# A change to a kernel

A Trainium2 kernel in raw Bass. Each change is traced through the code before it is run; then its result is given, and at the end why.

## The inputs

From the reference program:

~~~python
kernel_name = 'mk_gnn_preln_d1_gnn_r8_cac31f'
_drawn_inputs = setup_inputs
def setup_inputs(seed: int=0):
    np.random.seed(seed)
    _w = jnp.asarray
    def _rec_inputs():
        import jax
        import jax.numpy as jnp
        _gk = jax.random.key(seed)
        x = -0.0003713 + 1 * jax.random.normal(jax.random.fold_in(_gk, 1), (6250, 128), jnp.float32)
        _s = jax.random.randint(jax.random.fold_in(_gk, 2), (50000,), 0, 6250, jnp.int32)
        _d = jax.random.randint(jax.random.fold_in(_gk, 3), (50000,), 0, 6250, jnp.int32)
        _loop = jnp.arange(6250, dtype=jnp.int32)
        src = jnp.concatenate([_s, _d, _loop])
        dst = jnp.concatenate([_d, _s, _loop])
        _o = jnp.argsort(dst, stable=True)
        src = src[_o]
        dst = dst[_o]
        edge_type_8 = jax.random.randint(jax.random.fold_in(_gk, 12), (106250,), 0, 8, jnp.int32)
        return (x, src, dst, edge_type_8)
    x, src, dst, edge_type_8 = _rec_inputs()
    def _L0_gnn_setup():
        import jax, jax.numpy as jnp
        import numpy as np
        N_NODES = 12500
        N_EDGES = 75000
        DIM = 128
        NUM_RELS = 8
        key = jax.random.key(seed)
        k_x, k_ei, k_et, k_w, k_root = jax.random.split(key, 5)
        x = jax.random.normal(k_x, (N_NODES, DIM), dtype=jnp.float32)
        edge_index = jax.random.randint(k_ei, (2, N_EDGES), 0, N_NODES, dtype=jnp.int64)
        edge_type = jax.random.randint(k_et, (N_EDGES,), 0, NUM_RELS, dtype=jnp.int64)
        W = jax.random.normal(k_w, (NUM_RELS, DIM, DIM), dtype=jnp.float32) * 0.05
        W_root = jax.random.normal(k_root, (DIM, DIM), dtype=jnp.float32) * 0.05
        bias = jnp.zeros((DIM,), dtype=jnp.float32)
        return {'x': x, 'W': W, 'W_root': W_root, 'bias': bias, 'edge_index': edge_index, 'edge_type': edge_type}
    _L0_gnn_all = _L0_gnn_setup()
    _L0_gnn_in = {k: v for k, v in _L0_gnn_all.items() if k in ('W', 'W_root', 'bias')}
    del _L0_gnn_all
    return {'x': x, 'src': src, 'dst': dst, 'edge_type_8': edge_type_8, 'L0_gnn_W': _L0_gnn_in['W'], 'L0_gnn_W_root': _L0_gnn_in['W_root'], 'L0_gnn_bias': _L0_gnn_in['bias']}
def setup_inputs(seed=0):
    import zlib
    import numpy as np
    out = dict(_drawn_inputs(seed))
    spreads = {'L0_gnn_bias': (0.0, 0.1)}
    factors = {}
    for name, (base, spread) in spreads.items():
        noise = np.random.default_rng([zlib.crc32(name.encode()), seed]).standard_normal(out[name].shape)
        drawn = base * np.exp(spread * noise) if base else spread * noise
        out[name] = jnp.asarray(drawn.astype(out[name].dtype))
    for name, factor in factors.items():
        out[name] = (out[name] * factor).astype(out[name].dtype)
    return out
~~~

## The kernel

This version passes the check below. Parts that the changes do not touch are left out, as marked.

~~~python
from contextlib import ExitStack
from math import ceil, floor, sqrt
import numpy as np
import concourse.bass as bass
from concourse import mybir
P = 128
F = 128
R = 8
N = 6250
E = 106250
WHOLE = 48
SPARE = 5
RAW = P + SPARE
TILES = WHOLE + ceil((E - WHOLE * P) / RAW)
GT = 3
GROUPS = 5
IT = GT * GROUPS
BLK = 116
ITERS = ceil(TILES / IT)
BLOCKS = ceil(N / BLK)
LAG = 2
GALL = ceil(TILES / GT)
ENDG = (ITERS - 1) * GROUPS
TAILB = range(BLOCKS - LAG - 2, BLOCKS)
ENDB = TAILB[0]
ENDI = ITERS - 2
EARLY = ENDI * GROUPS
# ... lines 28 to 36 left out
RING = 5
LIVE = 4
SEG = BLK * R
RC = 126
RG = RC // GT
CHUNKS = ceil(TILES / RC)
# ... lines 43 to 56 left out
WINDOWS = [window(j) for j in range(GT)]
WINN = WINDOWS[-1][1]
WIN = WINN * R
OHW = max(b - a for a, b in WINDOWS) * R
SPAN = RING * BLK
TRASH = ceil(BLOCKS * SEG / P) * P
INV_STEPS = 3
# ... lines 64 to 69 left out
ZERO_CUTS = (0, 200, LIVE * BLK, SPAN + WINN)
# ... lines 71 to 74 left out
LOOPS = 16
SLOTS = 32
ABOVE = 4096.0
LOOP_FLAG = 1024.0
# ... lines 79 to 88 left out
def rgcn(nc, x, src, dst, etype, w, w_root, bias, out):
# ... lines 90 to 93 left out
    with ExitStack() as ctx:
        def sb(name, shape, dt=f32):
            return ctx.enter_context(nc.sbuf_tensor(name, shape, dt))
        def pb(name, shape, dt=f32):
            return ctx.enter_context(nc.psum_tensor(name, shape, dt))
        def sem(name):
            return ctx.enter_context(nc.semaphore(name))
        x_all = sb("x_all", [P, BLOCKS, F])
# ... lines 102 to 132 left out
        top = sb("top", [RC, CHUNKS, SLOTS])
        words_i = sb("words_i", [P, 2 * RC], i32)
        key_i = sb("key_i", [P, 2 * RC], i32)
# ... lines 136 to 143 stand in the diff
        onehot = sb("onehot", [P, IT, OHW])
        loophot = sb("loophot", [GT * SLOTS, GROUPS, WIN], bf16)
        loop_far = sb("loop_far", [GT * SLOTS, WIN])
        ring = sb("ring", [P, 2, R, SPAN + WINN])
        blk = sb("blk", [P, R, BLK])
# ... lines 149 to 152 left out
        h_own = sb("h_own", [P, F])
        hT = sb("hT", [P, BLK])
        tail_hT = sb("tail_hT", [P, len(TAILB), BLK])
# ... lines 156 to 162 stand in the diff
        ident = sb("ident", [P, P])
        ones = sb("ones", [P, P])
        ones_bf = sb("ones_bf", [P, P], bf16)
        flags_bf = sb("flags_bf", [GT * SLOTS, P], bf16)
        iota = sb("iota", [P, WIN])
        zeros = sb("zeros", [P, SEG])
# ... lines 169 to 176 stand in the diff
        row_bad = sb("row_bad", [RC, 4, CHUNKS])
        row_ok = sb("row_ok", [RC, CHUNKS])
        row_gap = sb("row_gap", [RC, 4, CHUNKS])
# ... lines 180 to 201 left out
        acc = pb("acc", [P, GROUPS, 2, 256])
        fin = pb("fin", [P, 2, 512])
        zp = pb("zp", [P, 512])
# ... lines 205 to 211 stand in the diff
        pads, ident_made, iota_made, laps_made, low_made, rows_made = (
            sem("pads"), sem("ident_made"), sem("iota_made"), sem("laps_made"), sem("low_made"), sem("rows_made"))
        eps_made, ones_made, zeros_made, ring_cleared, top_made = (
            sem("eps_made"), sem("ones_made"), sem("zeros_made"), sem("ring_cleared"), sem("top_made"))
        table_loaded = sem("table_loaded")
        stats_done, aggr_done, std_ready, rstd_done, norm_ready = (
            sem("stats_done"), sem("aggr_done"), sem("std_ready"), sem("rstd_done"), sem("norm_ready"))
        h_ready, h_stored = sem("h_ready"), sem("h_stored")
# ... lines 220 to 224 left out
        src0_i, base_ready, minus_base_ready = sem("src0_i"), sem("base_ready"), sem("minus_base_ready")
        laps_ready, at_ready, near_step = sem("laps_ready"), sem("at_ready"), sem("near_step")
# ... lines 227 to 231 left out
        onehot_ready, loop_far_ready, loophot_ready = sem("onehot_ready"), sem("loop_far_ready"), sem("loophot_ready")
        gathered = [sem(f"gathered{j}") for j in range(2 * IT)]
        group_summed, group_added = sem("group_summed"), sem("group_added")
        passed = sem("passed")
        fold_done, summed, slot_clear = sem("fold_done"), sem("summed"), sem("slot_clear")
        own_T, own_sb, own_part_made, blk_made = sem("own_T"), sem("own_sb"), sem("own_part_made"), sem("blk_made")
        cnt_T, cnt_sb, inv_step = sem("cnt_T"), sem("cnt_sb"), sem("inv_step")
        z_low, z_root, z_high = sem("z_low"), sem("z_root"), sem("z_high")
        term_added, y_ready, stored = sem("term_added"), sem("y_ready"), sem("stored")
# ... lines 241 to 246 stand in the diff
        g_idx_ready, g_gathered, g_keys, g_spread = sem("g_idx_ready"), sem("g_gathered"), sem("g_keys"), sem("g_spread")
        g_eq_ready, g_summed, g_put_ready, g_put_written = (
            sem("g_eq_ready"), sem("g_summed"), sem("g_put_ready"), sem("g_put_written"))
        g_in, g_sums_in, g_means, g_T = sem("g_in"), sem("g_sums_in"), sem("g_means"), sem("g_T")
        g_own, g_own_T, g_own_sb, g_means_sb, g_z, g_y, g_stored = (
            sem("g_own"), sem("g_own_T"), sem("g_own_sb"), sem("g_means_sb"), sem("g_z"), sem("g_y"), sem("g_stored"))
# ... lines 253 to 272 left out
        def terms_before(b):
            return (ADDS - 1) * b
# ... lines 275 to 284 left out
        leadT = acc_flat[0:RC, 1024:1024 + CHUNKS]
        baseT = acc_flat[:, 2048:2048 + CHUNKS * RG]
        fin_flat = fin[:, :, :].rearrange("p a w -> p (a w)")
        lapsT = fin_flat[0:1, 0:GALL]
        src0T = zp[:, 0:WHOLE]
        wordsT = acc_flat[:, 1536:1536 + 2 * RC]
        loopsT = acc_flat[0:GT * SLOTS, 0:2 * RG]
# ... lines 292 to 298 stand in the diff
            def rows_of(v, t, rows, chunks, w, step=RAW):
                ap = [[step, rows], [1, w]] if chunks is None else [[step, rows], [RC * step, chunks], [1, w]]
                return bass.AP(v.tensor, start_of(t), ap)
            def chunks(a, v):
# ... lines 303 to 305 left out
                sp.dma_start(e_rows_i[:, a, 1:CHUNKS - 1, 0:w], rows_of(v, RC, RC, CHUNKS - 2, w)).then_inc(done, 16)
# ... lines 307 to 387 left out
        def _(pool):
            nc.gpsimd.memset(ident[:, :], 0.0).then_inc(ident_made, 1)
            pool.wait_ge(ident_made, 1)
            nc.gpsimd.affine_select(out=ident[:, :], in_=ident[:, :], compare_op=ALU.not_equal, fill=1.0,
                                    base=0, pattern=[[-1, P]], channel_multiplier=1).then_inc(ident_made, 1)
            for a, v in ((0, 0), (1, PAD_DST), (2, PAD_TYPE)):
                nc.gpsimd.memset(e_rows_i[:, a, CHUNKS - 1, :], v).then_inc(pads, 1)
            nc.gpsimd.memset(x_all[:, LC, :], 0.0).then_inc(pads, 1)
            for nodes in (x_all, h_all):
                nc.gpsimd.memset(nodes[:, BLOCKS - 1, :], 0.0).then_inc(pads, 1)
            nc.gpsimd.iota(iota[:, :], [[1, WIN]], base=0, channel_multiplier=0,
                           allow_small_or_imprecise_dtypes=True).then_inc(iota_made, 1)
            nc.gpsimd.iota(laps_at[:, :], [[1, 1]], base=SPAN, channel_multiplier=SPAN,
# ... lines 401 to 409 stand in the diff
            pool.wait_ge(src0_i, 1)
# ... lines 411 to 426 left out
            with pool.If(general):
                nc.gpsimd.memset(g_low[:, :], 1.0).then_inc(g_const, 1)
                pool.wait_ge(g_const, 1)
                nc.gpsimd.affine_select(out=g_low[:, :], in_=g_low[:, :], compare_op=ALU.is_gt, fill=0.0,
                                        base=0, pattern=[[-1, P]], channel_multiplier=1).then_inc(g_const, 1)
# ... lines 432 to 434 left out
                with pool.Fori(0, RAW_TILES) as t:
# ... lines 436 to 442 left out
                    nc.gpsimd.indirect_dma_start(
                        out=sums, out_offset=bass.IndirectOffsetOnAxis(ap=g_put[:, :], axis=0),
                        in_=g_v[:, :], in_offset=None, compute_op=ALU.add).then_inc(g_added, 16)
        @block.scalar
        def _(act):
# ... lines 448 to 453 stand in the diff
                nc.scalar.activation(std[:, at], mv[:, at, 1], ACT.Sqrt, bias=eps[:, :]).then_inc(std_ready, 1)
            def tile_deviations(q):
                at = slice(q * GT, (q + 1) * GT)
                act.wait_ge(t_aggr_done, q + 1)
                nc.scalar.activation(t_std[:, at], t_mv[:, at, 1], ACT.Sqrt, bias=eps[:, :]).then_inc(t_std_ready, 1)
            def typed_offsets(c):
                nc.scalar.activation(e_rows[:, 2, c, 0:RAW], e_rows_i[:, 2, c, 0:RAW], ACT.Identity,
                                     bias=minus_base[:, c:c + 1], scale=float(WINN)).then_inc(type_conv, 1)
            deviations(0)
            for k in range(NORM_STEPS):
# ... lines 464 to 471 left out
                act.wait_ge(norm_ready, k + 1)
# ... lines 473 to 484 stand in the diff
                c0, n = PARTS[part]
# ... lines 486 to 496 left out
            def tile_h(q):
                act.wait_ge(t_norm_ready, q + 1)
                for t in range(q * GT, (q + 1) * GT):
                    nc.scalar.activation(hg[:, slot_of(t), :], hg[:, slot_of(t), :], ACT.Relu, bias=t_nmr[:, t:t + 1],
                                         scale=t_rstd[:, t:t + 1]).then_inc(t_h_ready, 1)
# ... lines 502 to 536 left out
            def iteration(i):
                b = block_of(i, LAG)
                slot = ring_slot(b) if b is not None else None
                for q in range(GROUPS):
# ... lines 541 to 554 left out
                    if b is not None:
                        if q == 3:
                            own_to_sbuf(b)
                        if q == 4:
                            counts_to_sbuf(b)
                            clear(b, slot, 1)
                            clear(b, slot, 0)
                    if part_at(i, q, 3, 2) is not None:
                        words_to_sbuf(part_at(i, q, 3, 2))
                    if static(i, STATICS - 2) and q == 2:
                        act.wait_ge(tail_T, 1)
                        nc.scalar.activation(tail_hT[:, :, :].rearrange("p b n -> p (b n)"), tailT,
# ... lines 567 to 579 stand in the diff
            act.wait_ge(flag_ready, 1)
            general = act.value_load(flag[0:1, 0:1], min_val=0, max_val=1)
            with act.If(general):
                def block_h(b, n):
# ... lines 584 to 592 left out
                    for r in range(R):
                        at = (r % (R // 2)) * BLK
                        nc.scalar.activation(blk[:, r, 0:n], fin[:, r // (R // 2), at:at + n], ACT.Copy).then_inc(g_means_sb, 1)
                block_h(0, BLK)
                with act.Fori(1, BLOCKS - 1) as b:
                    block_h(b, BLK)
                block_h(BLOCKS - 1, LASTN)
        @block.vector
# ... lines 601 to 607 stand in the diff
            nc.vector.tensor_copy(src_i[:, 0:WHOLE], src0T).then_inc(src0_i, 1)
            def moments(k):
                dve.wait_ge(x_in[k], 16 * (len(REST_CUTS) if k == NORM_STEPS - 1 else 1))
                for c in range(NORM_CUTS[k], NORM_CUTS[k + 1]):
                    last = nc.vector.bn_stats(stats[:, c, :], x_all[:, c, :])
                last.then_inc(stats_done, 1)
# ... lines 614 to 616 left out
                for c in range(NORM_CUTS[k], NORM_CUTS[k + 1]):
                    last = nc.vector.bn_aggr(mv[:, c, :], stats[:, c, :])
# ... lines 619 to 626 left out
            def tile_moments(q):
                for t in range(q * GT, (q + 1) * GT):
                    dve.wait_ge(gathered[t], 16)
                    last = nc.vector.bn_stats(t_stats[:, t, :], hg[:, slot_of(t), :])
                last.then_inc(t_stats_done, 1)
                dve.wait_ge(t_stats_done, q + 1)
                for t in range(q * GT, (q + 1) * GT):
                    last = nc.vector.bn_aggr(t_mv[:, t, :], t_stats[:, t, :])
# ... lines 635 to 651 left out
            def first_ranks():
                dve.wait_ge(rows_made, 1)
                nc.vector.tensor_scalar(off1[:, :], row_at[:, :], WHOLE - 0.5, 1000.0, ALU.is_lt, ALU.mult).then_inc(off_step, 1)
                nc.vector.tensor_scalar(off2[:, :], row_at[:, :], TILES - 1.5, 1000.0, ALU.is_gt, ALU.mult).then_inc(off_step, 1)
                dve.wait_ge(off_step, 2)
                nc.vector.scalar_tensor_tensor(out=off[:, :], in0=off1[:, :], scalar=1.0, in1=off2[:, :],
                                               op0=ALU.add, op1=ALU.add).then_inc(off_step, 1)
                dve.wait_ge(off_step, 3)
                nc.vector.tensor_tensor(rank_from[:, :], dst_of[:, :, 0], off[:, :], ALU.subtract).then_inc(off_step, 1)
                dve.wait_ge(off_step, 4)
# ... lines 662 to 668 stand in the diff
                return instruction.then_inc(prep_step, 1)
            def prep_done():
# ... lines 671 to 700 left out
            def spare_into_hole(part, k):
# ... lines 702 to 706 left out
                last = nc.vector.tensor_tensor(words[:, 0:n, 0:P], words[:, 0:n, 0:P], fill[:, k % 2, 0:n, :], ALU.add)
# ... lines 708 to 790 left out
            dve.wait_ge(key_ready, 1)
            dve.wait_ge(loop_key_ready, 1)
# ... lines 793 to 809 stand in the diff
                    rows, cols = slice(p0 // GROUPS, (p1 - 1) // GROUPS + 1), slice(p0 % GROUPS, (p1 - 1) % GROUPS + 1)
                    span = lambda v: v.rearrange("p (i q) -> p i q", q=cols.stop - cols.start)
                    last = nc.vector.scalar_tensor_tensor(out=at_i[:, rows, cols], in0=span(lapsT[:, p0 - 2:p1 - 2]),
                                                          scalar=-float(SPAN), in1=span(near[0:1, p0 - 2:p1 - 2]),
# ... lines 814 to 820 stand in the diff
                dve.load(at, at_i[0:1, bass.ds(i, 1), q0:q1].rearrange("p a q -> p (a q)"))
                return q0 * [None] + [dve.snap(reg, donate=True, min_val=0, max_val=SPAN - 1) for reg in at]
            def onehots(i, q, n, between):
                g = i * GROUPS + q
                if isinstance(g, int) and g in PART_GROUPS:
                    dve.wait_ge(key_ready, PART_GROUPS.index(g) + 1)
                    dve.wait_ge(loop_key_ready, PART_GROUPS.index(g) + 1)
                for j in range(n):
                    t = q * GT + j
                    a, e = WINDOWS[j]
                    nc.vector.tensor_scalar(onehot[:, t, 0:(e - a) * R].rearrange("p (r n) -> p r n", r=R), by_node[:, :, a:e],
                                            key_f[:, bass.ds(i * IT + t, 1)], None,
                                            ALU.is_equal).then_inc(onehot_ready, 1)
                    if between:
                        between.pop(0)()
            def add_group(g, q, place, cleared_slots=None):
                at = bass.ds(place, WINN)
                if cleared_slots is not None:
                    dve.wait_ge(slot_clear, cleared_slots)
                if not static(g):
                    dve.wait_ge(group_added, g)
                dve.wait_ge(group_summed, g + 1)
                nc.vector.tensor_tensor(ring[:, :, :, at], ring[:, :, :, at],
                                        acc[:, q, :, :].rearrange("p a (r n) -> p a r n", r=R),
                                        ALU.add).then_inc(group_added, 1)
# ... lines 846 to 862 left out
            def make_block(b):
                slot = bass.ds((b % RING) * BLK, BLK)
                dve.wait_ge(own_T, b + 1)
                for half, z_done in ((0, z_low), (1, z_high)):
                    rs = slice(half * (R // 2), (half + 1) * (R // 2))
# ... lines 868 to 893 left out
            def add_terms(b, terms):
                x_b = x_all[0:BLK, bass.ds(b, 1), :].rearrange("p a f -> p (a f)")
                def term(k):
                    def step():
# ... lines 898 to 917 left out
            def iteration(i):
                b, done = block_of(i, LAG), block_of(i, LAG + 1)
                at = None if static(i) else places_of(i)
                for q in range(GROUPS):
# ... lines 922 to 936 left out
                    if static(i):
                        if q == 0:
                            windows_in_ring()
                        if q == 1:
# ... lines 941 to 947 stand in the diff
                        finish_sums(b, min(i * GROUPS, GALL) if isinstance(i, int) else i * GROUPS)
# ... lines 949 to 1008 left out
            def rows_in_order():
                checked(nc.vector.tensor_scalar(row_bad[:, 0, :], row_gap[:, 0, :], from_node[:, 0:1], None, ALU.is_lt))
                checked(nc.vector.tensor_scalar(row_bad[:, 1, :], row_gap[:, 1, :], to_node[:, 0:1], None, ALU.is_ge))
# ... lines 1012 to 1014 left out
                checked(nc.vector.tensor_tensor(row_bad[:, :, :], row_bad[:, :, :],
# ... lines 1016 to 1023 stand in the diff
                checks_done()
            def whole_order():
                n = len(PARTS)
                limits = [(k * n, (k + 1) * n, limit, cmp) for k, (limit, cmp) in enumerate(
                    ((0.5, ALU.is_gt), (-1.5, ALU.is_lt), (0.5, ALU.is_gt), (-0.5, ALU.is_lt)))]
                limits.append((C1, C1 + 1, 0.5, ALU.is_gt))
                limits += [(C1 + 1 + c, C1 + 2 + c, limit, ALU.is_gt if op == ALU.max else ALU.is_lt)
                           for c, (values, op, limit) in enumerate(PLACE_LIMITS)]
                for c, e, limit, cmp in limits:
                    last = nc.vector.tensor_scalar(bad[:, c:e], ext[:, c:e], limit, None, cmp)
# ... lines 1034 to 1036 left out
            def add_tail_roots():
                x_tail = x_all[0:BLK, TAILB[0]:, :].rearrange("p b f -> p (b f)")
                dve.wait_ge(tail_root, 1)
                nc.vector.tensor_tensor(x_tail, tail_roots, x_tail, ALU.add).then_inc(tail_root_added, 1)
            def parts_ready():
                dve.wait_ge(key_ready, len(PARTS))
                dve.wait_ge(loop_key_ready, len(PARTS))
# ... lines 1044 to 1064 stand in the diff
                nc.vector.tensor_scalar(tail_unflag[:, at, :], tail_cntT[k], LOOP_FLAG / 2, 1.0 - LOOP_FLAG, ALU.is_ge,
                                        ALU.mult).then_inc(tail_inv_step, 1)
                dve.wait_ge(tail_inv_step, INV_STEPS * k + 1)
                nc.vector.scalar_tensor_tensor(out=tail_cnt1[:, at, :], in0=tail_cntT[k], scalar=1.0, in1=tail_unflag[:, at, :],
                                               op0=ALU.max, op1=ALU.add).then_inc(tail_inv_step, 1)
                dve.wait_ge(tail_inv_step, INV_STEPS * k + 2)
# ... lines 1071 to 1096 stand in the diff
                onehots(ENDI, 0, GT, inverse_counts(b0 - 1))
                add_group(EARLY - 2, 3, at[0])
                onehots(ENDI, 1, GT, add_terms(b0 - 1, range(0, 3)))
                add_group(EARLY - 1, 4, at[1])
                finish_sums(b0, EARLY)
                finish_sums(b1, EARLY)
                in_turn(add_terms(b0 - 1, range(3, ADDS)))
                make_last_block(b0)
# ... lines 1105 to 1117 stand in the diff
                dve.wait_ge(bad_sum, 1)
                nc.vector.tensor_scalar(flag[:, :], badT, 1.0, None, ALU.min).then_inc(flag_ready, 1)
# ... lines 1120 to 1132 stand in the diff
            general = dve.value_load(flag[0:1, 0:1], min_val=0, max_val=1)
            with dve.If(general):
# ... lines 1135 to 1138 left out
                chained(nc.vector.memset(g_h[:, F:VW], 0.0), 1)
# ... lines 1140 to 1177 left out
                def block_means(b, n, first_step):
# ... lines 1179 to 1183 left out
                    for r in range(R):
                        last = nc.vector.tensor_scalar(g_s[0:n, r, 0:F], g_s[0:n, r, 0:F], g_c[0:n, r:r + 1], None, ALU.mult)
# ... lines 1186 to 1194 left out
        def _(pe):
# ... lines 1196 to 1229 left out
            def sums_of(i, q, n):
                g = i * GROUPS + q
                if not static(i):
                    pe.wait_ge(group_added, g - GROUPS + 1)
                both = acc[:, q, :, :].rearrange("p a (r n) -> p a r n", r=R)
                for j in range(n):
                    t = q * GT + j
                    a, e = WINDOWS[j]
                    hot = onehot[:, t, 0:(e - a) * R]
                    pe.wait_ge(onehot_ready, i * IT + t + 1)
                    slot = slot_of(i * IT + t)
                    if from_x(i, q):
                        pe.wait_ge(t_h_ready, i * IT + t + 1)
                    else:
                        pe.wait_ge(gathered[slot], 16 * uses_to(i * IT + t))
                    nc.tensor.matmul(both[:, 0, :, a:e], hg[:, slot, :], hot.rearrange("p (r n) -> p r n", r=R),
                                     start=(j == 0), stop=(j == n - 1), skip_group_check=True)
                    halves = hot.bitcast(bf16).rearrange("p (r n h) -> p r n h", r=R, h=2)[:, :, :, 1]
                    nc.tensor.matmul(both[:, 1, :, a:e], ones_bf[:, :], halves,
                                     start=False, stop=False, skip_group_check=True)
                pe.wait_ge(loophot_ready, g + 1)
                nc.tensor.matmul(acc[:, q, 1, :], flags_bf[:, :], loophot[:, q, :],
                                 start=False, stop=True, skip_group_check=True).then_inc(group_summed, 1)
# ... lines 1253 to 1265 left out
            def relations(b, r0, r1, done):
                if r0 == 0 and done is None:
                    pe.wait_ge(blk_made, 2 * b + 2)
                if not static(b) and r0 == R // 2:
                    pe.wait_ge(y_ready, b)
                for r in range(r0, r1):
                    at = (r % (R // 2)) * F
                    last = nc.tensor.matmul(fin[0:BLK, r // (R // 2), at:at + F], blk[:, r, :], w_sb[:, r, :],
                                            start=True, stop=True)
                if done is not None:
                    last.then_inc(done, 1)
# ... lines 1277 to 1325 left out
            def tail_transposes():
                pe.wait_ge(group_added, (STATICS - 2) * GROUPS - 1)
                for k, b in enumerate(TAILB):
                    last = nc.tensor.transpose(tailT[:, k * BLK:(k + 1) * BLK], h_all[0:BLK, b, :], ident[0:BLK, 0:BLK])
                last.then_inc(tail_T, 1)
            def tail_products():
                pe.wait_ge(group_added, (STATICS - 1) * GROUPS - 1)
                for k, b in enumerate(TAILB):
                    to = tail_roots[:, k * F:(k + 1) * F]
                    nc.tensor.matmul(to, tail_hT[:, k, :], wr_sb[:, :], start=True, stop=False)
                    last = nc.tensor.matmul(to, ones[0:1, 0:BLK], bias_sb[:, :], start=False, stop=True)
                last.then_inc(tail_root, 1)
            def tail_counts(k, b, n):
                pe.wait_ge(summed, b + n)
                for j in range(n):
                    at = ((b + j) % RING) * BLK
                    for r in range(R):
# ... lines 1343 to 1353 stand in the diff
                root_of(b0 - 1)
# ... lines 1355 to 1365 stand in the diff
                pe.wait_ge(group_added, EARLY + 3)
                nc.tensor.matmul(badT, bad1[:, :], ones[:, 0:1], start=True, stop=True).then_inc(bad_sum, 1)
                sums_of(ITERS - 1, 0, GT)
# ... lines 1369 to 1376 stand in the diff
            with pe.If(general):
                with pe.Fori(0, RAW_TILES) as t:
                    pe.wait_ge(g_keys, t + 1)
                    nc.tensor.matmul(fin[:, 0, 0:P], g_key[:, :], ident[:, :], start=True, stop=True).then_inc(g_spread, 1)
                    pe.wait_ge(g_eq_ready, t + 1)
                    pe.wait_ge(g_gathered, 16 * (t + 1))
                    nc.tensor.matmul(fin[:, 1, 0:VW], g_eq[:, :], g_h[:, :], start=True, stop=True).then_inc(g_summed, 1)
                def block_out(b, n):
# ... lines 1385 to 1387 left out
                    for r in range(R):
                        at = (r % (R // 2)) * BLK
                        last = nc.tensor.transpose(fin[:, r // (R // 2), at:at + n], g_s[0:n, r, 0:F], ident[0:n, 0:n])
# ... lines 1391 to 1413 left out
~~~

## The check

Each version is built for the chip and then run in the instruction-level simulator with its race detector on. The run must end, and the outputs must be finite and agree with the reference within bounds. A version can fail by a data race, a semaphore race, a deadlock, NaN or inf, wrong values, a read of memory that it has not written, or a refusal by the build. The simulator fills memory that was never written with NaN and refuses most reads of bytes that still belong to an earlier tile.

## Change 1, to the kernel above

~~~diff
--- before.py
+++ after.py
@@ -136,8 +136,8 @@
         src_i = sb("src_i", [P, CHUNKS * RC], i32)
         key_f = sb("key_f", [P, CHUNKS * RC])
         loop_key = sb("loop_key", [GT * SLOTS, CHUNKS * RG])
-        base = sb("base", [P, CHUNKS * RG])
-        near = sb("near", [P, GALL])
+        base = sb("base", [P, max(CHUNKS * RG, ITERS * GROUPS)])
+        near = sb("near", [P, ITERS * GROUPS])
         laps = sb("laps", [P, GALL])
         at_i = sb("at_i", [1, ITERS, PLACES], i32)
         hg = sb("hg", [P, 2 * IT, F])
@@ -156,7 +156,7 @@
         tail_unflag = sb("tail_unflag", [BLK, len(TAILB), R])
         tail_cnt1 = sb("tail_cnt1", [BLK, len(TAILB), R])
         tail_inv = sb("tail_inv", [BLK, len(TAILB), R])
-        even = sb("even", [BLK, F])
+        tail_term = sb("tail_term", [BLK, R, F])
         w_sb = sb("w_sb", [P, R, F])
         wr_sb = sb("wr_sb", [P, F])
         bias_sb = sb("bias_sb", [1, F])
@@ -169,8 +169,8 @@
         eps = sb("eps", [P, 1])
         hole = sb("hole", [P, 1])
         laps_at = sb("laps_at", [P, 1])
-        low = sb("low", [P, ITERS * GROUPS])
-        dev = sb("dev", [P, GALL])
+        low = sb("low", [P, ITERS])
+        dev = sb("dev", [P, ITERS * GROUPS])
         in_group = sb("in_group", [RC, GT])
         from_node = sb("from_node", [RC, 1])
         to_node = sb("to_node", [RC, 1])
@@ -205,7 +205,6 @@
         own_part = fin[:, 0, 0:R // 2 * BLK].rearrange("p (r n) -> p r n", r=R // 2)
         cntT = zp[0:BLK, P:P + R]
         ownT = zp[:, 256:256 + BLK]
-        tail_own = zp[:, 0:R // 2 * BLK].rearrange("p (r n) -> p r n", r=R // 2)
         src0_in, consts_in = sem("src0_in"), sem("consts_in")
         edges_in = [sem("src_in"), sem("dst_in"), sem("type_in")]
         x_in = [sem(f"x_in{c}") for c in range(NORM_STEPS)]
@@ -241,6 +240,7 @@
         tail_T, tail_hT_ready, tail_root, tail_root_added, tail_cnt_T, tail_inv_step = (
             sem("tail_T"), sem("tail_hT_ready"), sem("tail_root"), sem("tail_root_added"), sem("tail_cnt_T"),
             sem("tail_inv_step"))
+        tail_terms_made, tail_z = sem("tail_terms_made"), sem("tail_z")
         check_step, bad_ready, bad_sum, flag_ready = sem("check_step"), sem("bad_ready"), sem("bad_sum"), sem("flag_ready")
         g_zeroed, g_added, g_step, g_const = sem("g_zeroed"), sem("g_added"), sem("g_step"), sem("g_const")
         g_edges, g_padded = sem("g_edges"), sem("g_padded")
@@ -292,7 +292,10 @@
         badT = acc_flat[0:1, 1024:1025]
         tailT = acc_flat[:, 1536:1536 + len(TAILB) * BLK]
         tail_roots = acc_flat[0:BLK, 1536:1536 + len(TAILB) * F]
+        tail_zs = [zp[0:BLK, k * F:(k + 1) * F] for k in range(len(TAILB))]
+        tail_by_dve = [R // 2 if b == BLOCKS - 1 else R for b in TAILB]
         tail_cntT = [acc_flat[0:BLK, at:at + n * R].rearrange("p (b r) -> p b r", r=R) for at, n in ((2048, 2), (1536, 1), (2048, 1))]
+        by_iteration = lambda v: v[:, 0:ITERS * GROUPS].rearrange("p (i q) -> p i q", q=GROUPS)
         heads_of = ident[0:RC, 0:RC].rearrange("p (g j) -> p g j", j=GT)
         @block.sync
         def _(sp):
@@ -401,9 +404,8 @@
                            allow_small_or_imprecise_dtypes=True).then_inc(laps_made, 1)
             nc.gpsimd.iota(row_at[:, :], [[RC, CHUNKS]], base=0, channel_multiplier=1,
                            allow_small_or_imprecise_dtypes=True).then_inc(rows_made, 1)
-            nc.gpsimd.iota(low[:, :], [[BLK, ITERS], [0, GROUPS]], base=-BLK, channel_multiplier=0,
+            nc.gpsimd.iota(low[:, :], [[BLK, ITERS]], base=-BLK, channel_multiplier=0,
                            allow_small_or_imprecise_dtypes=True).then_inc(low_made, 1)
-            nc.gpsimd.memset(zeros[:, :], 0.0).then_inc(zeros_made, 1)
             nc.gpsimd.memset(ones[:, :], 1.0).then_inc(ones_made, 1)
             nc.gpsimd.memset(ones_bf[:, :], 1.0).then_inc(ones_made, 1)
             nc.gpsimd.memset(flags_bf[:, :], LOOP_FLAG).then_inc(ones_made, 1)
@@ -448,6 +450,14 @@
             act.wait_ge(eps_made, 1)
             nc.scalar.activation(std[:, 0:1], eps[:, :], ACT.Sqrt).then_inc(table_loaded, 1)
             act.wait_ge(table_loaded, 1)
+            nc.scalar.activation(zeros[:, :], eps[:, :].to_broadcast([P, SEG]), ACT.Copy, scale=0.0).then_inc(zeros_made, 1)
+            act.wait_ge(zeros_made, 1)
+            def clear_columns(step):
+                at = slice(ZERO_CUTS[step], ZERO_CUTS[step + 1])
+                for a in range(2):
+                    nc.scalar.activation(ring[:, a, :, at], zeros[:, 0:at.stop - at.start].unsqueeze(1)
+                                         .to_broadcast([P, R, at.stop - at.start]), ACT.Copy).then_inc(ring_cleared, 1)
+            clear_columns(0)
             def deviations(k):
                 at = slice(NORM_CUTS[k], NORM_CUTS[k + 1])
                 act.wait_ge(aggr_done, k + 1)
@@ -473,12 +483,6 @@
                 for c in range(NORM_CUTS[k], NORM_CUTS[k + 1]):
                     nc.scalar.activation(h_all[:, c, :], x_all[:, c, :], ACT.Relu, bias=nmr[:, c:c + 1],
                                          scale=rstd[:, c:c + 1]).then_inc(h_ready, 1)
-            def clear_columns(step):
-                at = slice(ZERO_CUTS[step], ZERO_CUTS[step + 1])
-                for a in range(2):
-                    nc.scalar.activation(ring[:, a, :, at], zeros[:, 0:at.stop - at.start].unsqueeze(1)
-                                         .to_broadcast([P, R, at.stop - at.start]), ACT.Copy).then_inc(ring_cleared, 1)
-            act.wait_ge(zeros_made, 1)
             clear_columns(1)
             act.wait_ge(src0_i, 1)
             def words_to_sbuf(part):
@@ -567,13 +571,30 @@
                                              ACT.Copy).then_inc(tail_hT_ready, 1)
                     if part_at(i, q, 3, 4) is not None:
                         keys_to_float(part_at(i, q, 3, 4))
+            def tail_terms(b, inverses):
+                k = b - ENDB
+                act.wait_ge(tail_inv_step, INV_STEPS * inverses)
+                if k:
+                    act.wait_ge(tail_z, k)
+                for half, z_done in ((0, z_low), (1, z_high))[:tail_by_dve[k] // (R // 2)]:
+                    act.wait_ge(z_done, b + 1)
+                    for r in range(half * (R // 2), (half + 1) * (R // 2)):
+                        at = (r % (R // 2)) * F
+                        last = nc.scalar.activation(tail_term[:, r, :], fin[0:BLK, half, at:at + F], ACT.Copy,
+                                                    scale=tail_inv[:, k, r:r + 1])
+                    last.then_inc(tail_terms_made, 1)
             def end():
+                b0, b1, b2, b3 = TAILB
                 loop_onehot(EARLY + 1, 1)
                 loop_onehot(EARLY + 2, 2)
+                tail_terms(b0, 1)
                 loop_onehot(EARLY + 3, 3)
+                tail_terms(b1, 1)
                 loop_onehot(EARLY + 4, 4)
                 for q in range(2):
                     loop_onehot(ENDG + q, q)
+                tail_terms(b2, 2)
+                tail_terms(b3, 3)
             def all_sources():
                 act.wait_ge(src_ready, len(PARTS))
             run_iterations(act, iteration, end, all_sources)
@@ -601,7 +622,6 @@
         def _(dve):
             nc.vector.memset(eps[:, :], EPS).then_inc(eps_made, 1)
             nc.vector.memset(hole[:, :], HOLE).then_inc(eps_made, 1)
-            nc.vector.memset(ring[:, :, :, ZERO_CUTS[0]:ZERO_CUTS[1]], 0.0).then_inc(ring_cleared, 1)
             dve.wait_ge(src0_in, 16)
             nc.vector.tensor_copy(src0_rows[:, :], src0_rows_i[:, :]).then_inc(src0_f, 1)
             dve.wait_ge(src0_T, 1)
@@ -662,7 +682,7 @@
             def group_bases():
                 dve.wait_ge(base_T, 2)
                 nc.vector.tensor_scalar(minus_base[:, :], leadT, -1.0, None, ALU.mult).then_inc(minus_base_ready, 1)
-                nc.vector.tensor_copy(base[:, :], baseT).then_inc(base_ready, 1)
+                nc.vector.tensor_copy(base[:, 0:CHUNKS * RG], baseT).then_inc(base_ready, 1)
             steps = [0]
             def counted(instruction):
                 steps[0] += 1
@@ -793,17 +813,18 @@
             def windows_in_ring():
                 dve.wait_ge(low_made, 1)
                 dve.wait_ge(base_ready, 1)
-                nc.vector.tensor_tensor(dev[:, :], base[:, 0:GALL], low[:, 0:GALL], ALU.subtract).then_inc(near_step, 1)
+                low_of = low[:, :].unsqueeze(2).to_broadcast([P, ITERS, GROUPS])
+                nc.vector.tensor_tensor(by_iteration(dev), by_iteration(base), low_of, ALU.subtract).then_inc(near_step, 1)
                 dve.wait_ge(near_step, 1)
                 nc.vector.tensor_scalar(near[:, :], dev[:, :], 0.0, float(LIVE * BLK - WINN), ALU.max,
                                         ALU.min).then_inc(near_step, 1)
                 dve.wait_ge(near_step, 2)
                 nc.vector.tensor_scalar(near[:, EARLY:], near[:, EARLY:], float(BLK), None, ALU.max).then_inc(near_step, 1)
                 dve.wait_ge(near_step, 3)
-                nc.vector.tensor_tensor(near[:, :], near[:, :], low[:, 0:GALL], ALU.add).then_inc(near_step, 1)
+                nc.vector.tensor_tensor(by_iteration(near), by_iteration(near), low_of, ALU.add).then_inc(near_step, 1)
                 dve.wait_ge(laps_made, 1)
                 dve.wait_ge(near_step, 4)
-                nc.vector.tensor_scalar(laps[:, :], near[:, :], laps_at[:, 0:1], None, ALU.is_ge).then_inc(laps_ready, 1)
+                nc.vector.tensor_scalar(laps[:, :], near[:, 0:GALL], laps_at[:, 0:1], None, ALU.is_ge).then_inc(laps_ready, 1)
             def places():
                 dve.wait_ge(laps_T, 1)
                 for p0, p1 in ((2, GROUPS), (GROUPS, (ITERS - 1) * GROUPS), ((ITERS - 1) * GROUPS, GALL + 2)):
@@ -814,7 +835,7 @@
                                                           op0=ALU.mult, op1=ALU.add)
                 last.then_inc(at_ready, 1)
                 dve.wait_ge(at_ready, 1)
-                dve.wait_ge(ring_cleared, 3)
+                dve.wait_ge(ring_cleared, 4)
             by_node = iota[:, :].rearrange("p (r n) -> p r n", r=R)
             def places_of(i, q0=0, q1=GROUPS):
                 at = [dve.alloc_register(f"at{i if isinstance(i, int) else 'loop'}_{q}") for q in range(q0, q1)]
@@ -941,7 +962,7 @@
                             places()
                             at = places_of(i, 2)
                     if static(i, 2) and q == 2:
-                        dve.wait_ge(ring_cleared, 5)
+                        dve.wait_ge(ring_cleared, 6)
                     if not isinstance(g, int) or g >= 2:
                         add_group(g - 2, (q - 2) % GROUPS, at[q], 2 * (done + 1) if q == 2 and done is not None else None)
                     if q == 1 and b is not None:
@@ -1016,8 +1037,8 @@
                                                 row_ok[:, :].unsqueeze(1).to_broadcast([RC, 4, CHUNKS]), ALU.mult))
                 checks_done()
                 checked(nc.vector.tensor_reduce(ext[0:RC, C1:C1 + 1], row_bad[:, :, :], AX.XY, ALU.max))
-            PLACE_LIMITS = ((dev[:, :], ALU.max, LIVE * BLK - WINN + 0.5), (dev[:, :], ALU.min, -0.5),
-                            (dev[:, EARLY:], ALU.min, BLK - 0.5), (base[:, 0:1], ALU.max, 0.5))
+            PLACE_LIMITS = ((dev[:, 0:GALL], ALU.max, LIVE * BLK - WINN + 0.5), (dev[:, 0:GALL], ALU.min, -0.5),
+                            (dev[:, EARLY:GALL], ALU.min, BLK - 0.5), (base[:, 0:1], ALU.max, 0.5))
             def places_in_order():
                 for c, (values, op, limit) in enumerate(PLACE_LIMITS):
                     checked(nc.vector.tensor_reduce(ext[:, C1 + 1 + c:C1 + 2 + c], values, AX.X, op))
@@ -1044,21 +1065,22 @@
             def in_turn(steps):
                 for step in steps:
                     step()
-            def make_last_block(b):
+            def make_last_half(b, half):
                 slot = slice((b % RING) * BLK, (b % RING) * BLK + BLK)
                 h_b = tail_hT[:, b - ENDB, :].unsqueeze(1).to_broadcast([P, R // 2, BLK])
-                dve.wait_ge(summed, b + 1)
-                dve.wait_ge(y_ready, b)
-                if b == ENDB:
-                    dve.wait_ge(tail_hT_ready, 1)
-                for half, z_done in ((0, z_low), (1, z_high)):
-                    rs = slice(half * (R // 2), (half + 1) * (R // 2))
-                    dve.wait_ge(blk_made, 2 * b + half)
-                    nc.vector.scalar_tensor_tensor(out=tail_own, in0=ring[:, 1, rs, slot], scalar=LOOP_FLAG / 2, in1=h_b,
-                                                   op0=ALU.is_ge, op1=ALU.mult).then_inc(own_part_made, 1)
-                    dve.wait_ge(z_done, b)
-                    dve.wait_ge(own_part_made, 2 * b + half + 1)
-                    nc.vector.tensor_tensor(blk[:, rs, :], ring[:, 0, rs, slot], tail_own, ALU.add).then_inc(blk_made, 1)
+                rs = slice(half * (R // 2), (half + 1) * (R // 2))
+                if half == 0:
+                    dve.wait_ge(summed, b + 1)
+                    if b == ENDB:
+                        dve.wait_ge(tail_hT_ready, 1)
+                dve.wait_ge((z_low, z_high)[half], b)
+                nc.vector.scalar_tensor_tensor(out=blk[:, rs, :], in0=ring[:, 1, rs, slot], scalar=LOOP_FLAG / 2, in1=h_b,
+                                               op0=ALU.is_ge, op1=ALU.mult).then_inc(own_part_made, 1)
+                dve.wait_ge(own_part_made, 2 * b + half + 1)
+                nc.vector.tensor_tensor(blk[:, rs, :], ring[:, 0, rs, slot], blk[:, rs, :], ALU.add).then_inc(blk_made, 1)
+            def make_last_block(b):
+                make_last_half(b, 0)
+                make_last_half(b, 1)
             def last_inverses(k, b, n):
                 at = slice(b - ENDB, b - ENDB + n)
                 dve.wait_ge(tail_cnt_T, k + 1)
@@ -1071,26 +1093,22 @@
                 nc.vector.reciprocal(tail_inv[:, at, :], tail_cnt1[:, at, :]).then_inc(tail_inv_step, 1)
                 dve.wait_ge(tail_inv_step, INV_STEPS * (k + 1))
             def add_last_terms(b):
-                x_b = x_all[0:BLK, b, :]
-                dve.wait_ge(z_low, b + 1)
-                if b == ENDB:
+                k = b - ENDB
+                if k == 0:
                     dve.wait_ge(tail_root_added, 1)
-                for r in range(R):
-                    z = fin[0:BLK, r // (R // 2), (r % (R // 2)) * F:(r % (R // 2) + 1) * F]
-                    by = tail_inv[:, b - ENDB, r:r + 1]
-                    if r == R // 2:
-                        dve.wait_ge(z_high, b + 1)
-                    if r == 0:
-                        dve.wait_ge(y_ready, b)
-                        nc.vector.tensor_scalar(even[:, :], z, by, None, ALU.mult).then_inc(term_added, 1)
-                    else:
-                        to = x_b if r % 2 else even[:, :]
-                        if r > 1:
-                            dve.wait_ge(term_added, terms_before(b) + r - 1)
-                        nc.vector.scalar_tensor_tensor(out=to, in0=z, scalar=by, in1=to,
-                                                       op0=ALU.mult, op1=ALU.add).then_inc(term_added, 1)
-                dve.wait_ge(term_added, terms_before(b + 1))
-                nc.vector.tensor_tensor(x_b, even[:, :], x_b, ALU.add).then_inc(y_ready, 1)
+                if tail_by_dve[k] < R:
+                    dve.wait_ge(z_high, b + 1)
+                for j, r in enumerate(range(tail_by_dve[k], R)):
+                    if j:
+                        dve.wait_ge(term_added, terms_before(ENDB) + j)
+                    at = (r % (R // 2)) * F
+                    nc.vector.scalar_tensor_tensor(out=x_all[0:BLK, b, :], in0=fin[0:BLK, r // (R // 2), at:at + F],
+                                                   scalar=tail_inv[:, k, r:r + 1], in1=x_all[0:BLK, b, :],
+                                                   op0=ALU.mult, op1=ALU.add).then_inc(term_added, 1)
+                if tail_by_dve[k] < R:
+                    dve.wait_ge(term_added, terms_before(ENDB) + R - tail_by_dve[k])
+                dve.wait_ge(tail_z, k + 1)
+                nc.vector.tensor_tensor(x_all[0:BLK, b, :], tail_zs[k], x_all[0:BLK, b, :], ALU.add).then_inc(y_ready, 1)
             def end():
                 b0, b1, b2, b3 = TAILB
                 at, at_last = places_of(ENDI), places_of(ITERS - 1, 0, GALL + 2 - (ITERS - 1) * GROUPS)
@@ -1105,13 +1123,13 @@
                 add_group(EARLY, 0, at[2], 2 * b0)
                 onehots(ENDI, 2, GT, [])
                 last_inverses(0, b0, 2)
+                make_last_block(b1)
+                onehots(ENDI, 3, GT, [])
+                add_group(EARLY + 1, 1, at[3])
                 add_last_terms(b0)
-                onehots(ENDI, 3, GT, [])
-                make_last_block(b1)
-                add_group(EARLY + 1, 1, at[3])
-                add_last_terms(b1)
                 onehots(ENDI, 4, GT, [])
                 add_group(EARLY + 2, 2, at[4])
+                add_last_terms(b1)
                 for q in range(2):
                     onehots(ITERS - 1, q, GT, [])
                 add_group(EARLY + 3, 3, at_last[0])
@@ -1120,13 +1138,14 @@
                 add_group(EARLY + 4, 4, at_last[1])
                 finish_sums(b2, ENDG)
                 make_last_block(b2)
+                last_inverses(1, b2, 1)
                 add_group(ENDG, 0, at_last[2])
-                last_inverses(1, b2, 1)
-                add_last_terms(b2)
                 add_group(ENDG + 1, 1, at_last[3])
                 finish_sums(b3, GALL)
-                make_last_block(b3)
+                make_last_half(b3, 0)
                 last_inverses(2, b3, 1)
+                add_last_terms(b2)
+                make_last_half(b3, 1)
                 add_last_terms(b3)
             run_iterations(dve, iteration, end, parts_ready)
             dve.wait_ge(flag_ready, 1)
@@ -1343,11 +1362,26 @@
                         last = nc.tensor.transpose(tail_cntT[k][:, j, r:r + 1], ring[0:1, 1, r, at:at + BLK], ident[0:1, 0:1])
                 last.then_inc(tail_cnt_T, 1)
             def last_relations(b):
-                pe.wait_ge(blk_made, 2 * b + 1)
+                k = b - ENDB
+                for half, z_done in ((0, z_low), (1, z_high)):
+                    pe.wait_ge(blk_made, 2 * b + half + 1)
+                    if k:
+                        pe.wait_ge(tail_terms_made, 2 * (k - 1) + half + 1)
+                    else:
+                        pe.wait_ge(y_ready, b)
+                    for r in range(half * (R // 2), (half + 1) * (R // 2)):
+                        at = (r % (R // 2)) * F
+                        last = nc.tensor.matmul(fin[0:BLK, half, at:at + F], blk[:, r, :], w_sb[:, r, :], start=True, stop=True)
+                    last.then_inc(z_done, 1)
+            def add_up(b):
+                k = b - ENDB
                 pe.wait_ge(y_ready, b)
-                relations(b, 0, R // 2, z_low)
-                pe.wait_ge(blk_made, 2 * b + 2)
-                relations(b, R // 2, R, z_high)
+                for half in range(tail_by_dve[k] // (R // 2)):
+                    pe.wait_ge(tail_terms_made, 2 * k + half + 1)
+                    for r in range(half * (R // 2), (half + 1) * (R // 2)):
+                        last = nc.tensor.matmul(tail_zs[k], ident[0:BLK, 0:BLK], tail_term[:, r, :],
+                                                start=(r == 0), stop=(r == tail_by_dve[k] - 1))
+                last.then_inc(tail_z, 1)
             def end():
                 b0, b1, b2, b3 = TAILB
                 relations(b0 - 1, R // 2 - 1, R // 2, z_low)
@@ -1355,11 +1389,13 @@
                 relations(b0 - 1, R // 2, R, z_high)
                 sums_of(ENDI, 0, GT)
                 tail_counts(0, b0, 2)
+                sums_of(ENDI, 1, GT)
                 last_relations(b0)
-                sums_of(ENDI, 1, GT)
                 sums_of(ENDI, 2, GT)
+                add_up(b0)
                 last_relations(b1)
                 sums_of(ENDI, 3, GT)
+                add_up(b1)
                 pe.wait_ge(tail_inv_step, 2)
                 sums_of(ENDI, 4, GT)
                 pe.wait_ge(bad_ready, 1)
@@ -1369,8 +1405,10 @@
                 tail_counts(1, b2, 1)
                 last_relations(b2)
                 sums_of(ITERS - 1, 1, GT)
+                add_up(b2)
                 tail_counts(2, b3, 1)
                 last_relations(b3)
+                add_up(b3)
             run_iterations(pe, iteration, end, check_sum)
             pe.wait_ge(flag_ready, 1)
             general = pe.value_load(flag[0:1, 0:1], min_val=0, max_val=1)
~~~

### Trace

1. The diff, hunk by hunk.
 - `base`, `near`: now at least ITERS*GROUPS wide. `even` becomes `tail_term` [116, 8, 128]. `low` shrinks to [P, ITERS]; `dev` grows.
 - `tail_own` (zp) removed. Semaphores `tail_terms_made` and `tail_z` added. `tail_zs` are four 128-column slices of zp; `tail_by_dve` and `by_iteration` added.
 - Pool: `low` iota changed, `zeros` memset removed.
 - ACT: writes `zeros`, then `clear_columns(0)`; new `tail_terms`; `end` extended.
 - DVE: ring memset removed; `ring_cleared` waits 3→4 and 5→6; `windows_in_ring` with broadcasts; `PLACE_LIMITS` cut at GALL; `make_last_half`; `add_last_terms` rewritten; `end` reordered.
 - PE: `last_relations` rewritten, `add_up` added, `end` reordered.

2. Constants. TILES = 48 + ceil(100106/133) = 801, ITERS = 54, GALL = 267, ITERS*GROUPS = 270, CHUNKS = 7, RG = 42, CHUNKS*RG = 294. BLOCKS = 54, TAILB = 50..53, ENDI = 52, EARLY = 260, ENDG = 265.

3. Are columns 267..269 of the padded arrays written before being read? `base` is max(294, 270) = 294 wide and `base[:, 0:CHUNKS * RG]` fills all of it, with `base_ready` waited. `by_iteration(dev)` writes 270 columns, and `near` is written from the whole of `dev`. `low` as `[[BLK, ITERS]]`, base −116, broadcast over five groups, gives the old values. `laps` takes `near[:, 0:GALL]`, 267 to 267. The limit reductions stop at GALL, so the padding cannot raise the flag. Each stage waits on `near_step` 1 to 4. Closed.

4. `zeros`. It reads `eps`, behind `act.wait_ge(eps_made, 1)`. The VectorE queue runs in order and `eps` is its first memset, so a count of 1 means `eps`. EPS times 0.0 is 0. The write increments `zeros_made` once, as the memset did, and ACT waits on it before `clear_columns(0)`. The Trainium skill's ScalarE page warns about functions absent from the active table set, but says copy is a filler in every set; the table load therefore does not matter. A step-0 broadcast source is an ordinary read pattern.

5. `ring_cleared`. Step 0 now adds 2 (columns 0..200), step 1 adds 2, step 2 adds 2: 4 and 6. The old totals were 1+2 = 3 and 5. All increments come from ACT in order, so 4 names steps 0 and 1, and 6 names all three. Columns 0..200 are cleared before `places()` lets the first `add_group` go. Closed by `dve.wait_ge(ring_cleared, 4)`.

6. Can `blk` be overwritten while PE reads it? `make_last_half(50, 0)` waits z_low ≥ 50, which is block 49's low products; half 1 waits z_high ≥ 50. For b = 53 the values are 53 and 53. The in-place second operation waits `own_part_made` 2b+half+1 (101, 102 for b = 50; 107, 108 for b = 53). The skill's VectorE page warns that a same-engine read after write needs a semaphore; this wait supplies it.

7. `fin` banks. For k = 0, `last_relations` waits y_ready ≥ 50, so block 49's `own_part` and products have been consumed. For k = 1 it waits terms_made ≥ 1 and 2; k = 2: 3 and 4; k = 3: 5 and 6. ACT adds one per half, so bank 0 is rewritten only after ACT's last read of the previous block's half 0, and bank 1 likewise. For block 53, ACT reads half 0 after z_low ≥ 54 and DVE reads half 1 after z_high ≥ 54. These are different banks, and PE has left both.

8. zp bank. `tail_zs` ends at 4*128 = 512 floats, exactly one bank. Could PE write slice k+1 while DVE reads slice k? `add_up(b)` waits y_ready ≥ b: 51 for k = 1, set by DVE's read of slice 0; 52 and 53 follow. For k = 0, y_ready ≥ 50 covers block 49's root, own and count users through its data chain. `start=(r == 0)` clears accumulation bits over the bank, but only one group is open. Stop is at r = 7, or r = 3 for block 53. Correct.

9. `tail_term` reuse: ACT waits tail_z ≥ k, the completion of the previous block's sum. PE waits tail_terms_made 1,2 / 3,4 / 5,6 / 7. Block 53 raises it once, and 2*3+0+1 = 7. `tail_inv` waits are 3, 3, 6, 9, matching three steps per `last_inverses`.

10. `term_added`. The old tail made 8 increments between terms_before(b) and terms_before(b+1), so ADDS−1 = 8. Blocks 50..52 no longer increment. Block 53 runs r = 4..7 with waits 401, 402, 403, then 404. That matches `terms_before(ENDB)`. The sum is complete: root and x from `add_tail_roots`, r 0..3 through zp, r 4..7 on DVE.

11. Does the end deadlock? First stretch.
 - DVE makes blk 50 (blk_made 102), adds 260, makes the hot tiles for q = 2, then needs tail_cnt_T 1, which PE gives after `sums_of(ENDI, 0)`.
 - `make_last_block(b1)` needs z_low and z_high 51. PE reaches it after `sums_of(ENDI, 1)`, whose loophot is ACT's first item.
 - DVE adds 261 (summed 262) and waits tail_z 1. PE passes `sums_of(ENDI, 2)`, with hot tiles and loophot 263 ready, then `add_up(b0)`. ACT's `tail_terms(b0)` needs only inverse 3 and z 51. Moves on.
 - ACT's loop_onehot(263) follows, so `sums_of(ENDI, 3)` runs. `tail_terms(b1)` needs tail_z 1 and z 52; `add_up(b1)` needs y_ready 51. DVE then has tail_z 2.

12. Second stretch.
 - PE: sums for 264, then badT after group_added 263, which `add_group(EARLY + 2)` gave earlier. Then 265. `bad_ready`'s increment is in left-out lines and unchanged.
 - DVE adds 263, 264, makes blk 52, needs tail_cnt_T 2 (summed 53 only). Adds 265. Adding 266 needs PE past `last_relations(b2)`, which needs terms_made 3, 4: present.
 - `make_last_half(b3, 0)` needs z_low 53. tail_cnt_T 3 lies behind `add_up(b2)`, which needs y_ready 52 and terms 6; ACT has inverse 6, tail_z 2, z 53. No cycle.
 - `add_last_terms(b2)` has tail_z 3, then half 1, then `last_relations(b3)`, ACT half 0 (inverse 9, tail_z 3), `add_up(b3)` (y_ready 53, terms 7), tail_z 4. It ends.

13. Hot tile reuse after the reorder: `onehots(ENDI, 3)` overwrites group 258's tiles, and `add_group(EARLY - 2)` already waited for group_summed 259. `onehots(ITERS-1, 1)` overwrites group 261's tiles, waited by `add_group(EARLY + 1)` before it. The count areas: bank 3 is rewritten by `tail_counts(1)` after summed 53, past the read of group 263; bank 4 by `tail_counts(2)` after group 264 was added.

14. Could the identity product spread NaN? It contracts over 116 rows. Rows past node 6250 of block 53 (102..115) have cleared ring columns and zeroed h, and inverses of max(0, 1). All finite.

15. Operands: ACT reads PSUM and writes SBUF with a [116, 1] scale, which the skill gives as a legal pointer operand. PE reads SBUF `ident` and `tail_term` and writes PSUM from partition 0. Space grows by 4096 − 512 − 864 + 24 = 2744 bytes per partition; the total cannot be formed from the printed lines, so this stays the residual risk, with left-out users of the changed counts.

16. Weighing: no fault found. The riskiest new access is PE's write of the next `tail_zs` slice in the bank DVE reads, closed by `pe.wait_ge(y_ready, b)` in `add_up`. The expectation is that the version runs to its end with right values.

Verdict before the run: it passes the check (chance of passing: 84 in 100).

### Result

The version passed the check. It also gave the right result on a Trainium2 chip.

## Why change 1 passed

A near version failed with a data race:

~~~text
PsumBankConflict: PSUM bank conflict (core 0): PE WRITE(zp) and the earlier DVE READ(zp) both use PSUM bank 7, partitions 0-31, and nothing orders them: the earlier instruction is DVE instruction #2253 and engine PE is only synchronized with DVE instructions through #2251.
Prior Instruction I-10580 : DVE TensorTensor wait:S[tail_z]>=1 out=[dt.float32@x_all_set+6400:[[6912, 116], [1, 128]]] in=[dt.float32@zp_set:[[512, 116], [1, 128]], dt.float32@x_all_set+6400:[[6912, 116], [1, 128]]] op=AluOpType.add  update:S[y_ready]++1
[cut]
~~~

From that version to this one:

~~~diff
--- before.py
+++ after.py
@@ -294,5 +294,5 @@
         tail_roots = acc_flat[0:BLK, 1536:1536 + len(TAILB) * F]
         tail_zs = [zp[0:BLK, k * F:(k + 1) * F] for k in range(len(TAILB))]
-        tail_by_dve = [R - 2 if b == BLOCKS - 1 else R for b in TAILB]
+        tail_by_dve = [R // 2 if b == BLOCKS - 1 else R for b in TAILB]
         tail_cntT = [acc_flat[0:BLK, at:at + n * R].rearrange("p (b r) -> p b r", r=R) for at, n in ((2048, 2), (1536, 1), (2048, 1))]
         by_iteration = lambda v: v[:, 0:ITERS * GROUPS].rearrange("p (i q) -> p i q", q=GROUPS)
@@ -577,7 +577,7 @@
                 if k:
                     act.wait_ge(tail_z, k)
-                for half, z_done in ((0, z_low), (1, z_high)):
+                for half, z_done in ((0, z_low), (1, z_high))[:tail_by_dve[k] // (R // 2)]:
                     act.wait_ge(z_done, b + 1)
-                    for r in range(half * (R // 2), min((half + 1) * (R // 2), tail_by_dve[k])):
+                    for r in range(half * (R // 2), (half + 1) * (R // 2)):
                         at = (r % (R // 2)) * F
                         last = nc.scalar.activation(tail_term[:, r, :], fin[0:BLK, half, at:at + F], ACT.Copy,
@@ -1145,6 +1145,6 @@
                 make_last_half(b3, 0)
                 last_inverses(2, b3, 1)
+                add_last_terms(b2)
                 make_last_half(b3, 1)
-                add_last_terms(b2)
                 add_last_terms(b3)
             run_iterations(dve, iteration, end, parts_ready)
@@ -1376,9 +1376,8 @@
             def add_up(b):
                 k = b - ENDB
-                for half in range(2):
+                pe.wait_ge(y_ready, b)
+                for half in range(tail_by_dve[k] // (R // 2)):
                     pe.wait_ge(tail_terms_made, 2 * k + half + 1)
-                    if k == 0:
-                        pe.wait_ge(y_ready, b)
-                    for r in range(half * (R // 2), min((half + 1) * (R // 2), tail_by_dve[k])):
+                    for r in range(half * (R // 2), (half + 1) * (R // 2)):
                         last = nc.tensor.matmul(tail_zs[k], ident[0:BLK, 0:BLK], tail_term[:, r, :],
                                                 start=(r == 0), stop=(r == tail_by_dve[k] - 1))
~~~

The weakest point is the single `zp` bank. `tail_zs` puts four 128-column slices in it, so PE can write the sum of block 51 while DVE still reads that of block 50. Disjoint columns do not help: the Trainium skill's PSUM page forbids two engines on one bank and quadrant at once, and the message applies the same rule.

In this version `add_up` starts with `pe.wait_ge(y_ready, b)`. For block 51 that is 51, the increment of the DVE add which reads slice 0.

The near version waited there only under `if k == 0:`. Its message names this DVE add: `x_all_set+6400` is block 50 (6400 / 128), `zp_set` has offset 0, and it waits `tail_z` >= 1 and raises `y_ready`. The PE write is named only as `WRITE(zp)`; it is likely the first matmul of `add_up(b1)`. Its other wait, `tail_terms_made` >= 3, proves that ACT passed `tail_z` >= 1. ACT and DVE both start from that value, and ACT's progress says nothing about DVE's read. PE was synchronized only through #2251, short of #2253. Making the wait unconditional orders the pair, and blocks 52 and 53 likewise wait for 52 and 53.

The trace in hindsight. The forecast was right. Step 8 decided it: it asked whether PE could write the next slice while DVE reads the last, and closed that with `y_ready` 51, 52 and 53. The near run shows that this was the real risk. Step 10 inferred the 8 increments per block from the old tail, as the value of `ADDS` is left out. Step 12 left the increment of `bad_ready` to left-out lines, and step 15 could not form the space total. The pass settles those three doubts for this build, and the order traced in steps 11 and 12 ran to its end.

To carry over. When a tail places several blocks' sums in one PSUM bank, check that the engine writing the next slice waits for the reader of the previous one. A third engine released by the same semaphore as that reader does not prove the read has finished.
